# A change to a kernel

A Trainium2 kernel in raw Bass. Each change is traced through the code before it is run; then its result is given, and at the end why.

## The kernel

This version passes the check below. Parts that the changes do not touch are left out, as marked.

~~~python
from contextlib import ExitStack
import concourse.bass as bass
from concourse import mybir
ALU = mybir.AluOpType
ACT = mybir.ActivationFunctionType
AX_X = mybir.AxisListType.X
F32 = mybir.dt.float32
BF16 = mybir.dt.bfloat16
F16 = mybir.dt.float16
F32R = mybir.dt.float32r
I32 = mybir.dt.int32
P = 128
B, T = 8, 256
N = B * T
# ... lines 15 to 27 left out
KI = INNER // C
# ... lines 29 to 37 left out
KF, KS = F1 // P, FS // P
# ... lines 39 to 54 left out
    def wait(self, k=None):
# ... lines 56 to 58 left out
def pipeline(eng, front, main, back, n=B):
    front(0, 0)
    main(0, 0, (1, 1), None)
    main(1, 1, (2, 0), (0, 0))
    with eng.Fori(1, n // 2 - 1) as j:
        main(j * 2, 0, (j * 2 + 1, 1), (j * 2 - 1, 1))
        main(j * 2 + 1, 1, (j * 2 + 2, 0), (j * 2, 0))
    main(n - 2, 0, (n - 1, 1), (n - 3, 1))
    main(n - 1, 1, None, (n - 2, 0))
    back(n - 1, 1)
def pipeline_ahead(eng, early, late, main, back, n=B):
# ... lines 70 to 73 left out
    with eng.Fori(1, n // 2 - 1) as j:
# ... lines 75 to 81 left out
        last = pe.matmul(out, lhs[a], rhs[b], start=(start and i == 0),
                         stop=(stop and i == 2))
# ... lines 84 to 156 left out
def taylor_attention(nc, m, a):
    sem = m.sem
    with ExitStack() as ctx:
# ... lines 160 to 201 left out
        with nc.Block() as block:
            @block.sync
            def _(sp):
# ... lines 205 to 207 left out
                def place_parts(b, s):
# ... lines 209 to 219 left out
                    for x, (dst, order) in enumerate(((qs, Q_PART), (ks, K_PART))):
                        for j, part in enumerate(order):
                            sp.dma_start(dst[j * AF:(j + 1) * AF, s, :, :],
                                         a["qk_parts"][x, part, :, :].rearrange("(h f) t -> f h t", f=AF)
# ... lines 224 to 230 left out
                with sp.Fori(1, B // 2) as j:
# ... lines 232 to 270 left out
            def _(pe):
# ... lines 272 to 292 left out
                def broadcast_sums(b, s):
                    pe.wait_ge(z_inv, b + 1)
                    over(pe, norm.xt_ready, b + 3 if not isinstance(b, int) or b < B - 2 else B)
# ... lines 296 to 299 left out
                def out_project(b, s):
                    pe.wait_ge(o_normed, 2 * b + 2)
                    over(pe, v_spread, b + 3 if not isinstance(b, int) or b < B - 2 else B)
# ... lines 303 to 351 left out
                pipeline(pe, front, main, back)
            @block.scalar
            def _(act):
# ... lines 355 to 394 left out
                pipeline(act, front, main, lambda b, s: None)
# ... lines 396 to 476 left out
def shared_and_routed_experts(nc, m):
    sem = m.sem
    with ExitStack() as ctx:
# ... lines 480 to 518 left out
        with nc.Block() as block:
            @block.gpsimd
            def _(pool):
# ... lines 522 to 526 left out
                pipeline(pool, front, main, lambda b, s: None)
            @block.tensor
            def _(pe):
# ... lines 530 to 577 left out
                pipeline(pe, front, main, lambda b, s: None)
            @block.scalar
            def _(act):
# ... lines 581 to 608 left out
                pipeline(act, front, main, lambda b, s: None)
            @block.vector
            def _(dve):
# ... lines 612 to 715 left out
                pipeline(dve, front, main, lambda b, s: None)
def mlstm(nc, m):
    sem = m.sem
    with ExitStack() as ctx:
# ... lines 720 to 811 left out
        with nc.Block() as block:
# ... lines 813 to 859 left out
            def _(pe):
                m.wait_load(pe, 3)
                for part, turned in enumerate(((m.wq_turned, m.wk_turned), (m.wv_turned,))):
                    for i in range(KI):
                        o = w0[0:C, (part * KI + i) * GATE_W:(part * KI + i + 1) * GATE_W]
                        n = len(turned) * KI
                        for j in range(n):
                            wt, k = turned[j // KI], j % KI
                            row = (2 * KI if part else 0) + j
# ... lines 869 to 887 left out
                def gate_proj(b, s):
# ... lines 889 to 891 left out
                    for j in range(2 * KI):
                        part, i = j // KI, j % KI
                        rhs = xm[:, s, i, CONV_K - 1:XP] if part else xconv[:, s, i, :]
                        last = pe.matmul(misc[0:GATE_W, 0:T], gw[:, part, i, :], rhs,
# ... lines 896 to 920 left out
                def turn_rows(b, s):
                    pe.wait_ge(e_ready, b + 1)
                    pe.wait_ge(gate_steps, GATE * b + GATE)
                    pe.wait_ge(z_copied, 2 * b + 4 if not isinstance(b, int) or b < B - 1 else 2 * B)
# ... lines 925 to 929 left out
                def turn_out(b, s):
                    pe.wait_ge(o_copied, MG * (b + 1))
                    pe.wait_ge(z_copied, 2 * b + 5 if not isinstance(b, int) or b < B - 2 else 2 * B)
# ... lines 933 to 945 left out
                def down(b, s):
                    pe.wait_ge(gated_ready, b + 1)
                    pe.wait_ge(q_copied, b + 3 if not isinstance(b, int) or b < B - 2 else B)
# ... lines 949 to 1030 left out
            def _(act):
# ... lines 1032 to 1046 left out
                def activate_x(b, s):
# ... lines 1048 to 1050 left out
                    act.activation(xconv[:, s, :, :], xc[:, :, :], ACT.Silu).then_inc(x_act, 1)
                def activate_z(b, s):
                    act.wait_ge(z_copied, 2 * b + 2)
                    over(act, gated_ready, b - 1)
                    act.activation(zact[:, s, :, :], z[:, s, :, :], ACT.Silu).then_inc(z_act, 1)
# ... lines 1056 to 1318 left out
def expert_choice(nc, m, a, out):
# ... lines 1320 to 1322 left out
    with ExitStack() as ctx:
# ... lines 1324 to 1352 left out
        silu = sb("silu", [P, 2, T])
        act_e = sb("act_e", [P, 2, KF, CAP])
        act_s = act_e[:, :, 0:KS, :]
        y = sb("y", [P, 2, TT, D])
        turn, pl, pg0, pg1, pd0, pd1, pd2, pd3 = m.banks
        pgu = (pg0, pg1)
# ... lines 1359 to 1378 left out
        sh_silu = sem("ec_shared_silu")
        sh_act = sem("ec_shared_act")
# ... lines 1381 to 1420 left out
        def by_pairs(eng, body, n):
            with eng.Fori(0, n // 2) as j:
                body(j * 2, 0)
                body(j * 2 + 1, 1)
        def rounds_of(b):
            return 1 if isinstance(b, int) and b == B - 1 else 2
        with nc.Block() as block:
            @block.sync
            def _(sp):
# ... lines 1430 to 1453 left out
                pipeline(sp, store_x, store_rows, store_scores)
# ... lines 1455 to 1457 left out
                by_pairs(sp, store_y, B)
                load_gate_up(1, 1)
                def refill(e, s):
                    sp.wait_ge(w_split, len(ON_DVE) * (e + 1))
                    pass_gate(sp, m)
                    sp.wait_ge(w_split_pool, len(ON_POOL) * (e + 1))
                    load_gate_up(e + 2, s)
                    sp.wait_ge(down_done, e + 1)
                    load_down(e + 2, s)
                by_pairs(sp, refill, E1 - 2)
            @block.gpsimd
            def _(pool):
                pool.memset(thr[:, :], 0).then_inc(setup, 1)
                pool.memset(ones[:, :], 1.0).then_inc(setup, 1)
                by_pairs(pool, lambda b, s: norm.pool(pool, b, s), B)
                def gather(e, s):
                    pool.wait_ge(id_ready, e + 1)
                    if isinstance(e, int) and e == 0:
                        for k in range(2):
                            pool.wait_ge(x_stored[k], 8 * B)
                            pool.wait_ge(s_stored[k], 8 * B)
                    over(pool, xg_turned, e - 1)
                    over(pool, score_ready, e - 1)
                    pass_gate(pool, m)
                    for t in range(TT):
                        pool.indirect_dma_start(xg[:, s, t, :], None, a["xrows"][:, :],
                                                bass.IndirectOffsetOnAxis(ap=gather_ids[:, s, t:t + 1], axis=0)
                                                ).then_inc(x_gathered[s], 16)
                def scatter(e, s):
                    pool.wait_ge(y_ready, e + 1)
                    pool.wait_ge(ids_kept, e + 1)
                    if isinstance(e, int) and e == 0:
                        for k in range(2):
                            pool.wait_ge(y_stored[k], 8 * B)
                    else:
                        pool.wait_ge(y_added[1 - s], (e + s) * 16)
                    pass_gate(pool, m)
                    for t in range(TT):
                        pool.indirect_dma_start(out[:, :], bass.IndirectOffsetOnAxis(ap=ids[:, s, t:t + 1], axis=0),
                                                y[:, s, t, :], None, compute_op=ALU.add).then_inc(y_added[s], 16)
                def lower_weights(e, s, i):
                    pool.wait_ge(w_high, KF * e + i + 1)
                    w_, high, low = weights_of(s, i)
                    pool.tensor_tensor(low, w_, high, ALU.subtract).then_inc(w_split_pool, 1)
                def front(e, s):
                    gather(e, s)
                    lower_weights(e, s, 1)
                def main(e, s, nxt, prev):
                    if nxt:
                        gather(*nxt)
                    lower_weights(e, s, 5)
                    if nxt:
                        lower_weights(*nxt, 1)
                    scatter(e, s)
                pipeline(pool, front, main, lambda e, s: None, E1)
                for s in range(2):
                    pool.wait_ge(y_added[s], 16 * E1)
            @block.tensor
            def _(pe):
                def turn_x(b, s):
                    over(pe, xt_kept, b)
                    norm.pe(pe, b, s, turn)
                def choose(b, s):
                    pe.wait_ge(norm.xt_ready, b + 1)
                    over(pe, exped, b)
                    for t in range(TT):
                        for k in range(KD):
                            last = pe.matmul(pl[:, t * E1:(t + 1) * E1], m.xt[:, s, k, t * P:(t + 1) * P],
                                             m.gate1T[:, k, :], start=(k == 0), stop=(k == KD - 1))
                    last.then_inc(logits, 1)
                def turn_and_choose(b, s, nxt, prev):
                    if nxt:
                        turn_x(*nxt)
                    choose(b, s)
                def turn_first(b, s):
                    turn_x(b, s)
                    m.wait_load(pe, 4)
                    pe.wait_ge(setup, 2)
                pipeline(pe, turn_first, turn_and_choose, lambda b, s: None)
                def count(r):
                    pe.wait_ge(compared, r + 1)
                    for t in range(NT):
# ... lines 1540 to 1546 stand in the diff
                        n = KS * b + i
                        over(pe, sh_act, n - 1)
                        for part in range(2):
                            for k in range(KD):
                                rhs = xt_all[:, k, bass.ds(at, T)] if not isinstance(b, int) else xt_all[:, k, at:at + T]
                                last = pe.matmul(pgu[i % 2][:, part * T:(part + 1) * T],
                                                 m.ws_gu[:, part, k, i * P:(i + 1) * P], rhs,
                                                 start=(k == 0), stop=(k == KD - 1))
# ... lines 1555 to 1560 stand in the diff
                        for k in range(KS):
# ... lines 1562 to 1574 stand in the diff
                    for t in range(NT - 1):
                        last = pe.matmul(bank[:, (t + 1) * E1:NT * E1], ones[:, :], wide(src[:, t, :], 1, NT - 1 - t),
                                         start=False, stop=(t == NT - 2), skip_group_check=True)
                    return last
                pe.wait_ge(picked, 2)
                for t in range(NT):
                    pe.matmul(turn[:, 0:E1], ones[:, :], gt[:, t, :], start=(t == 0), stop=(t == NT - 1))
                prefix(pl, eq).then_inc(prefixed, 1)
                pe.wait_ge(picked, 3)
                prefix(pd1, sel).then_inc(prefixed, 1)
                def find(e, s):
                    pe.wait_ge(hot, e + 1)
                    over(pe, id_ready, e)
                    for h in range(TT):
                        for t in range(NT):
                            last = pe.matmul(pl[:, h:h + 1], onehot[:, t, h * P:(h + 1) * P], m.token_id[:, t, :],
                                             start=(t == 0), stop=(t == NT - 1))
                    last.then_inc(id_sums, 1)
                def turn_in(e, s):
                    pe.wait_ge(x_gathered[s], used(e, s) * 2 + 32)
                    over(pe, x_split, e)
                    for h in range(TT):
                        for k in range(KD):
                            last = pe.transpose(turn[0:C, k * CAP + h * P:k * CAP + (h + 1) * P],
                                                xg[:, s, h, k * C:(k + 1) * C], m.ident[:, :])
                    last.then_inc(xg_turned, 1)
                def front(e, s):
                    find(e, s)
                    turn_in(e, s)
                    gate_up(e, s, 0)
                def gate_up(e, s, i):
                    n = KF * e + i
                    if i == 0:
                        pe.wait_ge(x_split, e + 1)
                    over(pe, act_done, n - 1)
                    if i in ON_POOL:
                        pe.wait_ge(w_split_pool, len(ON_POOL) * e + ON_POOL.index(i) + 1)
                    else:
                        pe.wait_ge(w_split, len(ON_DVE) * e + ON_DVE.index(i) + 1)
                    for part in range(2):
                        for k in range(KD):
                            f = slice(i * P, (i + 1) * P)
                            last = matmul_split(pe, pgu[i % 2][:, part * CAP:(part + 1) * CAP],
                                                (wgu_high[:, part, k, f], wgu_low[:, part, k, f]),
                                                (xgt_high[:, s, k, :], xgt_low[:, s, k, :]),
                                                start=(k == 0), stop=(k == KD - 1))
                    last.then_inc(gu_done, 1)
                def down(e, s, i):
                    pe.wait_ge(act_done, KF * e + i + 1)
                    if i == 0:
                        pe.wait_ge(wd_in[s], used(e, s) + 16)
                        over(pe, y_ready, e - 1)
                    for h in range(TT):
                        last = pe.matmul((pd0, pd1, pd2, pd3)[2 * s + h][:, 0:D], act_e[:, s, i, h * P:(h + 1) * P],
                                         wd[:, s, i, :], start=(i == 0), stop=(i == KF - 1))
                    if i == KF - 1:
                        last.then_inc(down_done, 1)
                def main(e, s, nxt, prev):
                    for i in range(KF):
                        if i >= 1:
                            gate_up(e, s, i)
                            down(e, s, i - 1)
                        if i == 0 and nxt:
                            find(*nxt)
                        if i == TURN and nxt:
                            turn_in(*nxt)
                    if nxt:
                        gate_up(*nxt, 0)
                    down(e, s, KF - 1)
                pipeline(pe, front, main, lambda e, s: None, E1)
            @block.scalar
            def _(act):
                def copy_xt(b, s):
                    over(act, logits, b - 1)
                    norm.act(act, b, s, turn, m.xt[:, s, :, :])
                    at = b * T
                    dst = xt_all[:, :, bass.ds(at, T)] if not isinstance(b, int) else xt_all[:, :, at:at + T]
                    act.activation(dst, turn[0:C, :].rearrange("p (k n) -> p k n", k=KD), ACT.Copy).then_inc(xt_kept, 1)
                def choose(b, s):
                    act.wait_ge(logits, b + 1)
                    over(act, scored, b - 1)
                    act.activation(expn[:, s, :, :], pl[:, 0:TT * E1].rearrange("p (t e) -> p t e", t=TT),
                                   ACT.Exp, scale=-1.0).then_inc(exped, 1)
                def copy_and_choose(b, s, nxt, prev):
                    if nxt:
                        copy_xt(*nxt)
                    choose(b, s)
                pipeline(act, copy_xt, copy_and_choose, lambda b, s: None)
                def shared(b, s):
                    for i in range(KS):
                        n = KS * b + i
                        act.wait_ge(sh_gu, n + 1)
                        over(act, sh_act, n - 1)
                        act.activation(silu[:, (i + s) % 2, :], pgu[i % 2][:, 0:T], ACT.Silu).then_inc(sh_silu, 1)
                shared(0, 0)
                shared(1, 1)
                with act.Fori(1, B // 2) as j:
                    shared(j * 2, 0)
                    shared(j * 2 + 1, 1)
                def raise_weights(e, s, i):
                    act.wait_ge(wgu_in[s], used(e, s) + 16)
                    over(act, gu_done, KF * (e - 1) + i + 1 if not isinstance(e, int) or e > 0 else 0)
                    w_, high, low = weights_of(s, i)
                    act.activation(high, w_, ACT.Copy).then_inc(w_high, 1)
                def front(e, s):
                    for i in range(AHEAD):
                        raise_weights(e, s, i)
                    raise_x(e, s)
                def raise_x(e, s):
                    act.wait_ge(xg_turned, e + 1)
                    over(act, gu_done, KF * (e - 1))
                    act.activation(xgt_high[:, s, :, :], turn[0:C, :].rearrange("p (k n) -> p k n", k=KD),
                                   ACT.Copy).then_inc(x_high, 1)
                def main(e, s, nxt, prev):
                    for i in range(KF):
                        n = KF * e + i
                        act.wait_ge(gu_done, n + 1)
                        over(act, act_done, n - 1)
                        act.activation(silu[:, i % 2, :], pgu[i % 2][:, 0:CAP], ACT.Silu).then_inc(silu_done, 1)
                        if i == TURN and nxt:
                            raise_x(*nxt)
                        if i < KF - AHEAD:
                            raise_weights(e, s, i + AHEAD)
                        elif nxt:
                            raise_weights(*nxt, i + AHEAD - KF)
                    act.wait_ge(down_done, e + 1)
                    act.wait_ge(score_ready, e + 1)
                    over(act, y_added[s], used(e, s) * 2)
                    pass_gate(act, m)
                    for h in range(TT):
                        ins = act.activation(y[:, s, h, :], (pd0, pd1, pd2, pd3)[2 * s + h][:, 0:D], ACT.Copy,
                                             scale=topscore[:, s, h:h + 1])
                    ins.then_inc(y_ready, 1)
                act.wait_ge(sh_act, KS * B)
                for k in range(2):
                    act.wait_ge(y_stored[k], 8 * B)
                pipeline(act, front, main, lambda e, s: None, E1)
            @block.vector
            def _(dve):
                def apply(b, s):
                    over(dve, x_stored[s], used(b, s))
                    norm.dve_apply(dve, b, s)
                def choose(b, s):
                    dve.wait_ge(exped, b + 1)
                    st = Steps(dve, score_steps, SCORE, b)
                    over(dve, s_stored[s], used(b, s))
                    st.mark(dve.tensor_scalar(expn[:, s, :, :], expn[:, s, :, :], 1.0, None, ALU.add))
                    st.wait()
                    st.mark(dve.reciprocal(srow[:, s, :, :], expn[:, s, :, :]))
                    st.end()
                    st.wait()
                    dve.tensor_copy(tiles(score, b), srow[:, s, :, :]).then_inc(scored, 1)
                def early(b, s):
                    norm.dve_stats(dve, b, s)
                def late(b, s, ahead):
                    apply(b, s)
                    norm.dve_stats(dve, *ahead)
                def normalise_and_choose(b, s, nxt, ahead, prev):
                    if nxt:
                        apply(*nxt)
                    if ahead:
                        norm.dve_stats(dve, *ahead)
                    if prev:
                        choose(*prev)
                pipeline_ahead(dve, early, late, normalise_and_choose, choose)
                m.wait_load(dve, 4)
                dve.wait_ge(setup, 2)
                def try_bits(r):
                    st = Steps(dve, round_steps, ROUND, r)
                    if isinstance(r, int) and r == 0:
                        dve.wait_ge(scored, B)
                    else:
                        dve.wait_ge(round_steps, ROUND * r)
                    st.mark(dve.tensor_tensor(trial[:, :, :], wide(thr[:, :], 1, 3),
                                              m.bits[:, :, :], ALU.bitwise_or))
                    st.wait()
                    over(dve, counted, r)
                    dve.tensor_tensor(above[:, :, :, :], wide(score[:, :, :], 2, 3),
                                      wide(trial[:, :, :].bitcast(F32), 1, NT), ALU.is_ge).then_inc(compared, 1)
                def take_bits(r):
                    st = Steps(dve, round_steps, ROUND, r)
                    st.n = 1
                    dve.wait_ge(counted, r + 1)
                    cnt = turn[:, 0:3 * E1].rearrange("p (j e) -> p j e", j=3)
                    st.mark(dve.tensor_scalar(enough[:, :, :], cnt, float(CAP), None, ALU.is_ge))
                    st.mark(dve.tensor_scalar(m.bits[:, :, :], m.bits[:, :, :], 2, None, ALU.logical_shift_right))
                    st.wait(2)
                    st.mark(dve.tensor_reduce(passed[:, :], enough[:, :, :].rearrange("p j e -> p e j"), AX_X, ALU.add))
                    st.wait()
                    st.mark(dve.tensor_scalar(grow[:, :], passed[:, :], m.bit_value[:, 0:1], None, ALU.mult))
                    st.wait()
                    dve.tensor_scalar(m.bit_value[:, :], m.bit_value[:, :], 0.25, None, ALU.mult).then_inc(bit_scaled, 1)
                    st.mark(dve.tensor_tensor(thr[:, :], thr[:, :], grow[:, :], ALU.bitwise_or))
                    st.end()
                    dve.wait_ge(bit_scaled, r + 1)
                def multiply(b, s, i):
                    n = KS * b + i
                    dve.wait_ge(sh_silu, n + 1)
# ... lines 1773 to 1796 stand in the diff
                dve.tensor_tensor(eq[:, :, :], score[:, :, :], limit, ALU.is_equal).then_inc(picked, 1)
                dve.wait_ge(prefixed, 1)
                st = Steps(dve, placed, 3, 0)
                st.mark(dve.tensor_scalar(room[:, :], turn[:, 0:E1], -1.0, float(CAP), ALU.mult, ALU.add))
                st.wait()
                before = pl[:, 0:NT * E1].rearrange("p (t e) -> p t e", t=NT)
                st.mark(dve.tensor_tensor(place[:, :, :], before, wide(room[:, :], 1, NT), ALU.is_lt))
                st.wait()
                st.mark(dve.tensor_tensor(place[:, :, :], place[:, :, :], eq[:, :, :], ALU.mult))
                st.wait()
                dve.tensor_tensor(sel[:, :, :], place[:, :, :], gt[:, :, :], ALU.add).then_inc(picked, 1)
                dve.wait_ge(prefixed, 2)
                dve.wait_ge(picked, 3)
                before = pd1[:, 0:NT * E1].rearrange("p (t e) -> p t e", t=NT)
                dve.scalar_tensor_tensor(out=place[:, :, :], in0=before, scalar=1.0, in1=sel[:, :, :],
                                         op0=ALU.add, op1=ALU.mult).then_inc(place_ready, 1)
                dve.wait_ge(place_ready, 1)
                def mark_places(e, s):
                    over(dve, id_sums, e)
                    for t in range(NT):
                        ins = dve.tensor_scalar(onehot[:, t, :], m.iota1[:, :], place[:, t, bass.ds(e, 1)] if
                                                not isinstance(e, int) else place[:, t, e:e + 1], None, ALU.is_equal)
                    ins.then_inc(hot, 1)
                def take_ids(e, s):
                    dve.wait_ge(id_sums, e + 1)
                    dve.tensor_copy(gather_ids[:, s, :], pl[:, 0:TT]).then_inc(id_ready, 1)
                def take_scores(e, s):
                    dve.wait_ge(x_gathered[s], used(e, s) * 2 + 32)
                    over(dve, y_ready, e - 1)
                    at = D + e
                    src = xg[:, s, :, bass.ds(at, 1)] if not isinstance(e, int) else xg[:, s, :, at:at + 1]
                    dve.tensor_copy(topscore[:, s, :].unsqueeze(2), src).then_inc(score_ready, 1)
                def keep_ids(e, s):
                    dve.wait_ge(id_ready, e + 1)
                    over(dve, y_added[s], used(e, s) * 2)
                    dve.tensor_copy(ids[:, s, :], gather_ids[:, s, :]).then_inc(ids_kept, 1)
                def lower_weights(e, s, i):
                    if i in ON_DVE:
                        dve.wait_ge(w_high, KF * e + i + 1)
                        w_, high, low = weights_of(s, i)
                        dve.tensor_tensor(low, w_, high, ALU.subtract).then_inc(w_split, 1)
                def lower_x(e, s):
                    dve.wait_ge(x_high, e + 1)
                    dve.tensor_tensor(xgt_low[:, s, :, :], turn[0:C, :].rearrange("p (k n) -> p k n", k=KD),
                                      xgt_high[:, s, :, :], ALU.subtract).then_inc(x_split, 1)
                def late(e, s, ahead):
                    take_ids(e, s)
                    mark_places(*ahead)
                    for i in range(AHEAD):
                        lower_weights(e, s, i)
                    keep_ids(e, s)
                    take_scores(e, s)
                    lower_x(e, s)
                def main(e, s, nxt, ahead, prev):
                    for i in range(KF):
                        n = KF * e + i
                        dve.wait_ge(silu_done, n + 1)
                        over(dve, down_done, e - 1)
                        dve.tensor_tensor(act_e[:, s, i, :], silu[:, i % 2, :], pgu[i % 2][:, CAP:2 * CAP],
                                          ALU.mult).then_inc(act_done, 1)
                        if i == 0 and nxt:
                            take_ids(*nxt)
                        if i == TURN + 1 and nxt:
                            take_scores(*nxt)
                            lower_x(*nxt)
                            keep_ids(*nxt)
                        if i < KF - AHEAD:
                            lower_weights(e, s, i + AHEAD)
                        elif nxt:
                            lower_weights(*nxt, i + AHEAD - KF)
                        if i == 2 and ahead:
                            mark_places(*ahead)
                pipeline_ahead(dve, mark_places, late, main, lambda e, s: None, E1)
def build(nc, a, out, stop=4):
    a = dict(a, xrows=nc.dram_tensor("xrows", (N, XROW), F32).ap(),
             qk_parts=nc.dram_tensor("qk_parts", (2, 3, D, T), BF16).ap())
    with ExitStack() as ctx:
        m = Memory(nc, ctx)
        sb, sem = m.sb, m.lasting_sem
        m.banks = [ctx.enter_context(nc.psum_tensor(f"bank{i}", [P, 512], F32)) for i in range(8)]
# ... lines 1877 to 2022 left out
def kernel(**inputs):
# ... lines 2024 to 2033 left out
    return np.asarray(r.results[0]["out"]).reshape(B, T, D)
~~~

## The check

Each version is built for the chip and then run in the instruction-level simulator with its race detector on. The run must end, and the outputs must be finite and agree with the reference within bounds. A version can fail by a data race, a semaphore race, a deadlock, NaN or inf, wrong values, a read of memory that it has not written, or a refusal by the build. The simulator fills memory that was never written with NaN and refuses most reads of bytes that still belong to an earlier tile.

## Change 1, to the kernel above

~~~diff
--- before.py
+++ after.py
@@ -1540,7 +1540,7 @@
                         last = pe.matmul(turn[:, 0:3 * E1], ones[:, :], above[:, t, :, :],
                                          start=(t == 0), stop=(t == NT - 1))
                     last.then_inc(counted, 1)
-                def shared(b, s):
+                def shared(b, s, nxt, prev):
                     at = b * T
                     pe.wait_ge(xt_kept, b + 1)
                     for i in range(KS):
@@ -1555,6 +1555,9 @@
                         last.then_inc(sh_gu, 1)
                         if i < rounds_of(b):
                             count(2 * b + i)
+                        if i == 0 and prev:
+                            shared_down(*prev)
+                def shared_down(b, s):
                     pe.wait_ge(sh_act, KS * (b + 1))
                     over(pe, sh_y, b)
                     for t in range(TT):
@@ -1562,13 +1565,7 @@
                             last = pe.matmul(pd0[:, t * D:(t + 1) * D], act_s[:, s, k, t * P:(t + 1) * P],
                                              m.ws_d[:, k, :], start=(k == 0), stop=(k == KS - 1))
                     last.then_inc(sh_down, 1)
-                shared(0, 0)
-                shared(1, 1)
-                with pe.Fori(1, B // 2 - 1) as j:
-                    shared(j * 2, 0)
-                    shared(j * 2 + 1, 1)
-                shared(B - 2, 0)
-                shared(B - 1, 1)
+                pipeline(pe, lambda b, s: None, shared, shared_down)
                 def prefix(bank, src):
                     flat = src[:, :, :].rearrange("p t e -> p (t e)")
                     pe.matmul(bank[:, 0:NT * E1], m.below[:, :], flat, start=True, stop=False, skip_group_check=True)
@@ -1773,24 +1770,21 @@
                     over(dve, sh_down, b - 1)
                     dve.tensor_tensor(act_s[:, s, i, :], silu[:, (i + s) % 2, :], pgu[i % 2][:, T:2 * T],
                                       ALU.mult).then_inc(sh_act, 1)
-                def shared(b, s):
+                def shared(b, s, nxt, prev):
                     for i in range(KS):
                         if i < rounds_of(b):
                             try_bits(2 * b + i)
                         multiply(b, s, i)
                         if i < rounds_of(b):
                             take_bits(2 * b + i)
+                        if i == 1 and prev:
+                            sum_up(*prev)
+                def sum_up(b, s):
                     dve.wait_ge(sh_down, b + 1)
                     over(dve, y_stored[s], used(b, s))
                     dve.tensor_tensor(y[:, s, :, :], tiles(m.h, b), pd0[:, 0:TT * D].rearrange("p (t n) -> p t n", t=TT),
                                       ALU.add).then_inc(sh_y, 1)
-                shared(0, 0)
-                shared(1, 1)
-                with dve.Fori(1, B // 2 - 1) as j:
-                    shared(j * 2, 0)
-                    shared(j * 2 + 1, 1)
-                shared(B - 2, 0)
-                shared(B - 1, 1)
+                pipeline(dve, lambda b, s: None, shared, sum_up)
                 limit = wide(thr[:, :].bitcast(F32), 1, NT)
                 dve.wait_ge(round_steps, ROUND * ROUNDS)
                 dve.tensor_tensor(gt[:, :, :], score[:, :, :], limit, ALU.is_gt).then_inc(picked, 1)
~~~

### Trace

1. The hunks in order.
   - PE `shared` gains `nxt, prev`. It touches `pgu` (pg0, pg1), `turn`, `sh_gu`, `sh_act`, `counted`.
   - After the gate matmuls and count of `i == 0`, PE runs `shared_down(*prev)`: reads `act_s`, writes pd0, increments `sh_down`.
   - The tail of PE `shared` becomes `shared_down(b, s)`, with its waits on `sh_act` and `sh_y`.
   - The PE trip list becomes `pipeline(pe, lambda b, s: None, shared, shared_down)`.
   - DVE `shared` gains `nxt, prev`, and at `i == 1` runs `sum_up(*prev)`.
   - The tail of DVE `shared` becomes `sum_up`: waits `sh_down`, `y_stored[s]`; reads pd0 and `m.h`; writes `y`; increments `sh_y`.
   - The DVE trip list becomes a `pipeline`. The ACT `shared` block, `silu` and `multiply` are unchanged.

2. Trip list. `pipeline` calls `main(0, 0, (1, 1), None)`, `main(1, 1, (2, 0), (0, 0))`, then j = 1..2 gives b = 2, 3, 4, 5, then 6, 7, then `back(7, 1)`. Prev is 0, 1, ..., 6 for b = 1..7, and 7 goes to `back`. Each b gets one `shared_down` and one `sum_up`, and the arities match. `shared_down` and `sum_up` are defined before `pipeline` runs. In the loop, prev is `(j * 2 - 1, 1)` or `(j * 2, 0)`, so s matches the parity of b. Names and counts close.

3. Does it deadlock? Take b = 1. PE issues the gate matmuls of i = 0, then `count(2)` waits `compared` 3, raised by DVE `try_bits(2)` after DVE has finished all of b = 0. DVE's b = 0 needs only `sh_silu` up to KS, which needs `sh_gu` up to KS, all issued in PE's b = 0. `shared_down(0)` waits `sh_act >= KS`, which is met, and raises `sh_down` to 1. DVE at b = 1, i = 1 waits `sh_down >= 1` in `sum_up(0)`; PE raises it without needing anything from DVE after that point. At b = 2, PE `shared_down(1)` needs `sh_y >= 1`, given by `sum_up(0)` in DVE's b = 1. At the end, `shared_down(7)` needs `sh_y >= 7`, given by `sum_up(6)` in DVE's b = 7, and `sum_up(7)` needs `sh_down` 8. No cycle appears.

4. Does the delayed `act_s` read stay safe? `multiply` for b = 2 writes slot s = 0 after `over(dve, sh_down, b - 1)`, that is `sh_down >= 1`, so the PE has read b = 0's slot. For b = 7 it asks for 6, covering b = 5 in the same slot 1. That wait already fits one trip of delay.

5. Does pd0 stay safe? One bank holds the sums. PE overwrites it for b only after `sh_y >= b`, so `sum_up(b - 1)` has finished reading. DVE reads after `sh_down >= b + 1`. Both directions are held by a semaphore.

6. Which waits went with the moved block? Formerly, `pe.wait_ge(sh_act, KS * (b + 1))` stood between the last gate matmuls of b and the first of b + 1. So on the PE nothing of b + 1 could start until every `multiply` of b was complete. Now the gate matmuls of (b + 1, i = 0) come before it. Their remaining guards are `pe.wait_ge(xt_kept, b + 1)` and `over(pe, sh_act, n - 1)`. The body of `over` is in the left-out lines; its uses (`over(pe, sh_y, b)` before overwriting what b - 1 left) show that it waits for the given count.

7. What does `sh_act >= n - 1` cover? It covers multiplies 0 .. n - 2, and leaves multiply n - 1 open. At b = 1, i = 0, n = KS, the open one is (b = 0, i = KS - 1). The value of KS is `FS // P`, and FS is left out, so both parities are needed. `rounds_of` returns 2 and `i == 1` must occur for `sum_up` to run at all, so KS is at least 2.

8. KS odd, for instance 3. Multiply 2 is (b = 0, i = 2), and its operand bank is `pgu[2 % 2]` = pg0. The new matmul n = 3 is (b = 1, i = 0), also `pgu[0]` = pg0, and waits only `sh_act >= 2`. ACT's Silu of n = 2 and DVE's `pgu[i % 2][:, T:2 * T]` read for n = 2 may still be pending. For KS = 3, the count at i = 1 waits `compared >= 2`, raised before multiply 1, so it adds nothing for n = 2. No count follows i = 2, since `i < rounds_of(b)` is false. TensorE writes pg0 while ACT or DVE has yet to read it: unordered, and the same bank. The Trainium skill's PSUM page says two engines on one bank and quadrant at once raise a collision, and that the hardware does not arbitrate.

9. KS even, for instance 2. Does pg0 then escape? The open multiply is i = 1 in pg1, while the new matmul writes pg0, whose multiply 0 is covered by `sh_act >= 1`. The banks close. The `silu` slots must be tried too, since ACT writes `silu[:, (i + s) % 2, :]`. For b = 0, s = 0 the slots are 0, 1; for b = 1, s = 1 they are 1, 0. So n = 1 and n = 2 share slot 1.

10. Guards for that slot. ACT at n = 2 waits `sh_gu >= 3` and `over(act, sh_act, n - 1)`, that is `sh_act >= 1`, covering multiply 0 only. Formerly `sh_gu` 3 itself came after PE's wait for `sh_act >= 2`, so DVE's read of slot 1 was complete. Now PE raises `sh_gu` 3 after waiting `sh_act >= 1`. `count(1)` before it waits `compared >= 2`, and DVE raises that in `try_bits(1)`, ahead of `multiply(0, 0, 1)`. So nothing orders ACT's write of slot 1 for n = 2 after DVE's `multiply` read of slot 1 for n = 1. The Trainium skill's overview states that engines run in parallel and synchronize only through semaphores.

11. Is there any third guard? `count(2)` and `shared_down(0)` come after the gate matmuls that raise `sh_gu`, so they cannot hold them back. The `xt_kept` values were reached during the earlier choose phase. The middle trip b = 4 repeats the pattern: with KS = 2, n = 8 waits `sh_act >= 7`, leaving n = 7 (b = 3, s = 1, i = 1, slot 0) open against n = 8 (s = 0, i = 0, slot 0). At b = 7 the same holds: n = 14 in slot 1 against n = 13 (b = 6, i = 1) in slot 1. Each parity of KS therefore has an unguarded reuse at every batch boundary.

12. Remaining places. `sum_up` writes `y[:, s, :, :]` after `over(dve, y_stored[s], used(b, s))`, as before, one trip later. The later `pl`, pd1 and `turn` uses follow `picked` waits, and DVE reaches `picked` after `sum_up(7)`. No new operand shape or engine appears, so a build refusal has no ground here.

13. Weighing. Semaphore counts and progress are sound, and `act_s` and pd0 are held. The fault is the lost implicit barrier: `silu` (KS even) or pg0 (KS odd) is overwritten without an order against the previous batch's last multiply. Wrong values are possible on some schedules, but the missing order exists on every schedule and is met at b = 1, so the race detector should report first. Forecast: a data race.

Verdict before the run: it fails with a data race (chance of passing: 5 in 100).

### Result

The version failed with a data race.

~~~text
PsumBankConflict: PSUM bank conflict (core 0): Activation READ(bank2) and the earlier PE WRITE(bank2) both use PSUM bank 2, partitions 0-31, and nothing orders them: the earlier instruction is PE instruction #2952 and engine Activation is only synchronized with PE instructions through #2951.
Prior Instruction I-8312 :  PE Matmult wait:S[ec_shared_act]>=2 out=[dt.float32@bank2_set:[[512, 128], [1, 256]]] in=[dt.float32@ec_xt_all_set+256:[[4096, 96], [1, 256]], dt.float32@ec_wgu_set+3072:[[6144, 96], [1, 128]]] start_tensor_calc=True stop_tensor_calc=False tile_size=(128, 128) tile_position=(0, 0) 
Current Instruction I-9741 : ACT Activation wait:S[ec_shared_act]>=1 out=[dt.float32@ec_silu_set:[[512, 128], [1, 256]]] in=[dt.float32@bank2_set:[[512, 128], [1, 256]], 0, 1, 0] func=ActivationFunctionType.Silu  update:S[ec_shared_silu]++1
~~~

## Trying a fix

Step 8 found this. Bank 2 is pg0; PE's `ec_shared_act` >= 2 gives n = 3 (b = 1, i = 0), ACT's >= 1 gives n = 2, so KS is 3. Banks must alternate across batches; `(i + s) % 2` supplies that without another wait.

~~~diff
--- before.py
+++ after.py
@@ -1550,5 +1550,5 @@
                             for k in range(KD):
                                 rhs = xt_all[:, k, bass.ds(at, T)] if not isinstance(b, int) else xt_all[:, k, at:at + T]
-                                last = pe.matmul(pgu[i % 2][:, part * T:(part + 1) * T],
+                                last = pe.matmul(pgu[(i + s) % 2][:, part * T:(part + 1) * T],
                                                  m.ws_gu[:, part, k, i * P:(i + 1) * P], rhs,
                                                  start=(k == 0), stop=(k == KD - 1))
@@ -1663,5 +1663,5 @@
                         act.wait_ge(sh_gu, n + 1)
                         over(act, sh_act, n - 1)
-                        act.activation(silu[:, (i + s) % 2, :], pgu[i % 2][:, 0:T], ACT.Silu).then_inc(sh_silu, 1)
+                        act.activation(silu[:, (i + s) % 2, :], pgu[(i + s) % 2][:, 0:T], ACT.Silu).then_inc(sh_silu, 1)
                 shared(0, 0)
                 shared(1, 1)
@@ -1769,5 +1769,5 @@
                     dve.wait_ge(sh_silu, n + 1)
                     over(dve, sh_down, b - 1)
-                    dve.tensor_tensor(act_s[:, s, i, :], silu[:, (i + s) % 2, :], pgu[i % 2][:, T:2 * T],
+                    dve.tensor_tensor(act_s[:, s, i, :], silu[:, (i + s) % 2, :], pgu[(i + s) % 2][:, T:2 * T],
                                       ALU.mult).then_inc(sh_act, 1)
                 def shared(b, s, nxt, prev):
~~~

With KS = 3, `(i + s) % 2` follows the parity of n, so a bank returns after two rounds and `sh_act >= n - 1` covers its last reader, multiply n - 2. The `silu` slots already follow that parity. All three engines must name the same bank, and they do. No count or space changes. The remaining risk is a fault in the left-out lines hidden by this one; the waits on `act_s`, pd0 and the expert phase appear sufficient. Chance of passing: 92 in 100.

The patched version passed the check.

The patched version passed, so the reported conflict is gone; it was not run on a chip. The patch cures the fault and keeps the overlap, with no wait added. The three index edits were tested only together. "Banks must alternate across batches" is too strong: a wait for `sh_act` of n at `i == 0` would also order the reuse, at the price of some overlap. No other printed place needs mending.

## Why change 1 failed

The deciding rule is in the message: one PSUM bank, two engines, no order. Before the change, `pe.wait_ge(sh_act, KS * (b + 1))` stood at the end of `shared`, ahead of every matmul of b + 1, and hid the repeated bank. The code shows that a chip could lose operands; the Trainium skill's PSUM page adds that the hardware does not arbitrate collisions.

The trace in hindsight. The forecast was right. Step 8 decided it.

Step 3 has one false statement: "DVE's b = 0 needs only `sh_silu` up to KS". `take_bits` also waits `counted` 1 and 2, which PE raises in its own b = 0, so the absence of deadlock still stands.

Steps 7 to 11 rested on the left-out FS. The message settles KS = 3, so the even branch does not arise: `silu` slots run 0, 1, 0, then 1, 0, 1, and neither the failing version nor the patched version has the second fault named there. The meaning of `over` inferred in step 6 agrees with the printed waits of 2 and 1.

To carry over. When a wait moves later to overlap batches, list the buffers it protected across the batch boundary, and check for each one that a remaining wait covers the slot's last use, given how its slot index runs there. An index by `i % 2` repeats a slot when the inner count is odd, and a wait of n - 1 does not cover that.
